# A change to a kernel

A Trainium2 kernel in raw Bass. Each change is traced through the code before it is run; then its result is given, and at the end why.

## The inputs

From the reference program:

~~~python
kernel_name = 'mk_xattn_seq_d4_seqx_r8_0dcd55'
~~~

The reference program's inputs, by name, type and shape:

~~~text
x: float32 [4, 256, 160]
ctx_2048: float32 [4, 256, 256]
fside_S_0: float32 [256]
L0_xattn_W_q: float32 [160, 160]
L0_xattn_W_k: float32 [256, 160]
L0_xattn_W_v: float32 [256, 160]
L0_xattn_W_k_ip: float32 [256, 160]
L0_xattn_W_v_ip: float32 [256, 160]
L0_xattn_W_out: float32 [160, 160]
L0_xattn_b_out: float32 [160]
L1_xattn_Wq: float32 [160, 160]
L1_xattn_Wk: float32 [256, 160]
L1_xattn_Wv: float32 [256, 160]
L1_xattn_Wk_ip: float32 [256, 160]
L1_xattn_Wv_ip: float32 [256, 160]
L1_xattn_Wout: float32 [160, 160]
L1_xattn_bout: float32 [160]
L2_xattn_Wq: float32 [160, 160]
L2_xattn_Wk: float32 [160, 256]
L2_xattn_Wv: float32 [160, 256]
L2_xattn_Wk_ip: float32 [160, 256]
L2_xattn_Wv_ip: float32 [160, 256]
L2_xattn_Wo: float32 [160, 160]
L2_xattn_bo: float32 [160]
L3_xattn_to_q_w: float32 [160, 160]
L3_xattn_to_k_w: float32 [256, 160]
L3_xattn_to_v_w: float32 [256, 160]
L3_xattn_to_k_object_w: float32 [256, 160]
L3_xattn_to_v_object_w: float32 [256, 160]
L3_xattn_to_k_others_w: float32 [256, 160]
L3_xattn_to_v_others_w: float32 [256, 160]
L3_xattn_to_k_ip_w: float32 [256, 160]
L3_xattn_to_v_ip_w: float32 [256, 160]
L3_xattn_to_out_w: float32 [160, 160]
L3_xattn_to_out_b: float32 [160]
~~~

## The kernel

This version passes the check below. Parts that the changes do not touch are left out, as marked.

~~~python
from contextlib import ExitStack
import concourse.bass as bass
from concourse import mybir
F32 = mybir.dt.float32
BF16 = mybir.dt.bfloat16
ACT = mybir.ActivationFunctionType
ALU = mybir.AluOpType
AX = mybir.AxisListType
P = 128
B, S, C, E, T = 4, 256, 160, 256, 256
H, D = 20, 8
NL = 4
SLOTS = NL * B
SCALE = float(D) ** -0.5
HALF = C // 2
QUADS = H // 4
NS = H // 2
NPROD = 6
ROWS = NPROD * D
QT = S // P
KT = T // P
EPS2 = 1e-24
SEGS = [
# ... lines 24 to 29 left out
PATTERN = [0, 1, 1, 2]
HROWS = [32, 32, 32, 64]
NIP0 = 4
def layer(s):
    return s // B
def batch(s):
    return s % B
def v_parts(l):
    segs = SEGS[l][:1] if l == 0 else SEGS[l]
    pairs = [(c, g) for c in range(KT) for g, (a, z) in enumerate(segs) if a < (c + 1) * P and z > c * P]
    return [pairs[i:i + 3] for i in range(0, len(pairs), 3)]
def t_rounds(l):
    units = H * HROWS[l] // P
    n = 3 if l < 3 else 4
    return [list(range(i, min(i + n, units))) for i in range(0, units, n)]
# ... lines 45 to 47 left out
def behind(s, h):
    if h >= 4:
        return (s, h - 4) if 0 <= s < SLOTS else None
    return (s - 1, H + h - 4) if s >= 1 and s - 1 not in (B - 1, SLOTS - 1) else None
def hops(s):
    at = [[] for _ in range(H)]
# ... lines 54 to 91 stand in the diff
    return [2, 3] if s < 2 * B else [2, 3, 7]
def exp_banks(s):
    return [0, 1, 7] if layer(s) == 1 else [0, 1]
class Plan:
    def __init__(self):
        self.hop, n, used = {}, 0, {5: 0, 6: 0}
        for s in range(FIRST, LAST + 1):
            for pos in hops(s):
                for key in pos:
                    bank = hop_banks(s)[n % len(hop_banks(s))]
# ... lines 102 to 108 left out
        self.unit, last, n = {}, {}, 0
        for a in range(SLOTS):
            for j in range(QUADS):
                for u in range(4):
                    banks = score_banks(a - 2 + (j + 2) // QUADS)
                    bank = banks[n % len(banks)]
# ... lines 115 to 117 left out
        self.st, last = {}, {}
        for n in range(SLOTS * H):
            banks = exp_banks(n // H)
            bank = banks[n % len(banks)]
            self.st[n] = (bank, last.get(bank))
            last[bank] = n
        self.st_on_7 = last[7]
        self.split, n = {}, 0
# ... lines 126 to 131 left out
def program(nc, t):
    plan = Plan()
    with ExitStack() as ctx:
        def sb(name, shape, dt=F32):
            return ctx.enter_context(nc.sbuf_tensor(name, shape, dt))
        def sem(name):
            return ctx.enter_context(nc.semaphore(name))
        bank = [ctx.enter_context(nc.psum_tensor(f"bank{i}", [P, 512], F32)) for i in range(8)]
        xT = sb("xT", [HALF, 2, B * S])
        ctxT = sb("ctxT", [P, 2, B * T])
        text = sb("text", [P, B * KT, E])
        wq = sb("wq", [HALF, NL, 2, C])
        wo = sb("wo", [HALF, NL, 2, C])
        bo = sb("bo", [HALF, NL, 2])
        wk = [sb(f"wk{l}", [P, len(SEGS[l]), 2, C]) for l in range(NL)]
        wv = [sb(f"wv{l}", [P, len(SEGS[l]), 2, C]) for l in range(NL)]
        spatial = sb("spatial", [P, QT])
# ... lines 149 to 154 left out
        ksplit = sb("ksplit", [HALF, 3, 2, T], BF16)
        qsplit = sb("qsplit", [HALF, 3, 2, S], BF16)
        rest = sb("rest", [HALF, 2 * T])
        negmax = sb("negmax", [P, 2, QT, 4 * H])
        maxrest = sb("maxrest", [P, QT, 4 * H])
        maxsplit = sb("maxsplit", [P, QT, 3, 4 * H], BF16)
        maxT = sb("maxT", [120, 2, S], BF16)
        probs = sb("probs", [P, 8, KT, S])
# ... lines 163 to 166 left out
        rsum = sb("rsum", [P, QT, H, 4])
        scaled = sb("scaled", [P, 12, 4, D])
        attn = sb("attn", [P, QT, C])
        attnT = sb("attnT", [HALF, 2, S])
        s_ip = sb("s_ip", [P, 4, QT, H, NIP0])
        norm2 = sb("norm2", [P, 2, QT, H])
        dots = sb("dots", [P, QT, H, NIP0])
# ... lines 174 to 179 left out
        ipprod = sb("ipprod", [P, NIP0, C])
        qfull = sb("qfull", [HALF, 2, S])
        kfull = sb("kfull", [HALF, 2, NTEXT])
        textip = sb("textip", [NTEXT, T])
# ... lines 184 to 189 stand in the diff
        q_dram = nc.dram_tensor("q_dram", [SLOTS, 3, 2, HALF * S], BF16).ap()
        m_dram = nc.dram_tensor("m_dram", [SLOTS, 240, S], BF16).ap()
        loaded_x = sem("loaded_x")
        loaded_ctx = [sem(f"loaded_ctx{b}") for b in range(B)]
        loaded_text = sem("loaded_text")
        loaded_wk = [sem(f"loaded_wk{l}") for l in range(NL)]
# ... lines 196 to 198 left out
        q_stored = sem("q_stored")
        m_stored = sem("m_stored")
        k_loaded = [sem(f"k_loaded{i}") for i in range(4)]
        q_loaded = [sem(f"q_loaded{i}") for i in range(4)]
# ... lines 203 to 209 stand in the diff
        o_full = sem("o_full")
        outT_ready = sem("outT_ready")
        y_full = sem("y_full")
        y_free = sem("y_free")
        hop_full = sem("hop_full")
        hop_taken = {5: sem("hop5_taken"), 6: sem("hop6_taken")}
        high_ready = sem("high_ready")
        rest_ready = sem("rest_ready")
        split_ready = sem("split_ready")
        maxsplit_ready = sem("maxsplit_ready")
        attn_ready = sem("attn_ready")
# ... lines 221 to 227 left out
        weights_ready = sem("weights_ready")
# ... lines 229 to 233 left out
        ones_ready = sem("ones_ready")
        dve_step = sem("dve_step")
        pool_step = sem("pool_step")
# ... lines 237 to 242 stand in the diff
            return bank[plan.hop[key][1]]
        def tr_view(l, key, units):
            r = HROWS[l]
            return hop_view(key)[:, 0:len(units) * P].rearrange("p (h r) -> p h r", r=r)
        def taken(eng, key):
            _, b, before = plan.hop[key]
            eng.wait_ge(hop_taken[b], before + 1)
        def last_values_hop(s):
            return ("V", s, len(v_parts(layer(s))) - 1)
        def st_count(s, h):
            return s * H + h + 1
# ... lines 254 to 260 left out
        def _(sp):
            def load(dst, name, done):
                sp.dma_start(dst, t[name]).then_inc(done, 16)
            load(wk[0][:], "wk0", loaded_wk[0])
            sp.dma_start(ctxT[:, :, 0:T], t["ctxT"][:, :, 0:T]).then_inc(loaded_ctx[0], 16)
            load(wq[:], "wq", loaded_x)
            load(xT[:], "xT", loaded_x)
            def load_later(s):
                if s == FIRST:
                    for b in range(1, B):
                        sp.dma_start(ctxT[:, :, b * T:(b + 1) * T], t["ctxT"][:, :, b * T:(b + 1) * T])\
                            .then_inc(loaded_ctx[b], 16)
# ... lines 273 to 288 left out
            for s in range(FIRST, LAST):
# ... lines 290 to 319 left out
                if s >= 1 and layer(s - 1) == NL - 1:
                    taken(sp, ("OUT", s - 1))
                    b = batch(s - 1)
                    sp.dma_start(t["out"][:, :, b * S:(b + 1) * S], xT[:, :, b * S:(b + 1) * S]).then_inc(out_stored, 16)
                if k < SLOTS:
                    sp.wait_ge(split_ready, plan.split[("Q", k)] + 1)
                    sp.dma_start(q_dram[k].rearrange("a h (p t) -> p (a h) t", p=HALF),
                                 qsplit[:].rearrange("p a h t -> p (a h) t")).then_inc(q_stored, 16)
# ... lines 328 to 332 left out
            sp.dma_start(t["out"][:, :, b * S:(b + 1) * S], xT[:, :, b * S:(b + 1) * S]).then_inc(out_stored, 16)
            sp.wait_ge(out_stored, 16 * B)
        @block.tensor
        def _(pe):
            mm = nc.tensor.matmul
            def begin(key):
                n, b, before = plan.hop[key]
                if before:
                    pe.wait_ge(hop_taken[b], before)
                if key == plan.first_on_6_after_text:
                    pe.wait_ge(y_free, B * H)
                return bank[b]
            def scores_for_max(a, j, u):
                qt, half = heads_of(u)
                n, b, last = plan.unit[(a, j, u)]
                if j == 0 and u == 0:
                    pe.wait_ge(k_loaded[batch(a)], k_loaded_count(a))
                    pe.wait_ge(q_loaded[batch(a)], 96 * (layer(a) + 1))
# ... lines 351 to 357 stand in the diff
                    ins = mm(out[:, i * T:(i + 1) * T],
                             qstack[r0:r0 + ROWS, batch(a), 2 * j + i, qt * P:(qt + 1) * P],
                             kstack[r0:r0 + ROWS, batch(a), 2 * j + i, :],
                             start=True, stop=True)
                ins.then_inc(s_full, 1)
            def scores_for_exp(s, h):
                if h == 0:
                    pe.wait_ge(m_loaded[batch(s)], 32 * (layer(s) + 1))
# ... lines 366 to 372 stand in the diff
                out = bank[b]
                for c in range(KT):
                    ins = mm(out[:, c * S:(c + 1) * S],
                             kstack[r0:r0 + rows, batch(s), h // 2, c * P:(c + 1) * P],
# ... lines 377 to 401 stand in the diff
                    pe.wait_ge(y_free, n - 1)
                elif n == 0:
                    pe.wait_ge(text_masked, 1)
                    pe.wait_ge(hop_taken[6], plan.hops_on_6_before_text)
                pe.wait_ge(probs_ready, st_count(s, h))
                out = bank[6 + n % 2]
                for qt in range(QT):
                    for c in range(KT):
# ... lines 410 to 421 stand in the diff
                if kind == "NORM":
                    pe.wait_ge(ones_ready, 1)
                    pe.wait_ge(ipsq_ready, 1)
                    out = begin(key)
# ... lines 426 to 450 stand in the diff
                    n = 3 * len(SEGS[l]) * H
                    for qt in range(QT):
                        flat = maxsplit[:, qt].rearrange("p a n -> p (a n)")
# ... lines 454 to 456 left out
                elif kind == "T":
                    _, _, n, qt = key
                    units = t_rounds(l)[n]
                    per = 4 * HROWS[l] // P
                    pe.wait_ge(outT_ready, s * QUADS + units[-1] // per + 1)
# ... lines 462 to 465 left out
                elif kind == "AT":
                    pe.wait_ge(attn_ready, s + 1)
                    out = begin(key)
                    for half in range(2):
# ... lines 470 to 479 stand in the diff
                    if s == 0:
                        pe.wait_ge(loaded_const, 16 * 6)
                    out = begin(key)
# ... lines 483 to 520 left out
                elif kind == "SEMT":
                    out = begin(key)
                    for c in range(KT):
                        ins = mm(out[:, c * S:(c + 1) * S], textip[:, c * P:(c + 1) * P], pfullT[:],
                                 start=True, stop=True)
# ... lines 526 to 532 stand in the diff
                        scores_for_exp(s, h)
                    if 0 <= a < SLOTS:
# ... lines 535 to 548 stand in the diff
        @block.scalar
        def _(act):
            def copy(out, in_, scale=None):
                if scale is None:
                    return nc.scalar.activation(out, in_, ACT.Copy)
# ... lines 554 to 561 stand in the diff
                    q = s * QUADS + h // 4
                    act.wait_ge(o_full, q - 1)
                    if q - 1 <= B * QUADS:
# ... lines 565 to 572 stand in the diff
                per = 4 * HROWS[l] // P
                if j == 0 and s >= 1:
                    last = t_rounds(layer(s - 1))
                    act.wait_ge(hop_full, full_of(("T", s - 1, len(last) - 1, QT - 1)))
                act.wait_ge(o_full, n + 1)
                copy(outT[:, per * j:per * (j + 1), :],
                     bank[4][:, 0:per * S].rearrange("p (u q) -> p u q", u=per)).then_inc(outT_ready, 1)
            def square_norm(s, h):
                n = s * H + h
                if h == 0 and s >= 2:
                    act.wait_ge(attn_ready, s - 1)
# ... lines 584 to 591 left out
            def image_exponentials(s):
                act.wait_ge(fused_ready, s + 1)
                nc.scalar.activation(fused[:, 2], fused[:, 1], ACT.Exp, scale=SCALE).then_inc(fexp_ready, 1)
            def hop(key):
                kind, s = key[0], key[1]
                l, b = layer(s), batch(s)
                n, hb, _ = plan.hop[key]
                src = bank[hb]
# ... lines 600 to 626 left out
                elif kind == "V":
                    act.wait_ge(hop_full, n + 1)
                    buf = vals[PATTERN[l]]
# ... lines 630 to 642 left out
                    ins.then_inc(hop_taken[hb], 1)
                elif kind == "VIP":
                    act.wait_ge(hop_full, n + 1)
                    if s >= 2 and key[2] == 0:
                        act.wait_ge(attn_ready, s - 1)
                    m = 3 if key[2] == 0 else 1
                    copy(v_ip[:, s % 2, 3 * key[2]:3 * key[2] + m, :],
                         src[:, 0:m * C].rearrange("p (n c) -> p n c", n=m)).then_inc(hop_taken[hb], 1)
                elif kind == "FULL":
                    act.wait_ge(hop_full, n + 1)
                    if b:
                        act.wait_ge(hop_full, full_of(("SEMT", s - 1)))
                    copy(textip[:, NTEXT:T], src[0:NTEXT, 0:T - NTEXT]).then_inc(textip_ready, 1)
# ... lines 656 to 660 left out
                    ins.then_inc(hop_taken[hb], 1)
                elif kind == "PT":
                    act.wait_ge(hop_full, n + 1)
                    copy(pfullT[:], src[0:NTEXT, 0:S]).then_inc(hop_taken[hb], 1)
                elif kind == "SEM":
                    act.wait_ge(hop_full, n + 1)
                    if b >= 2:
                        act.wait_ge(s_free, (s - 1) * 4 * QUADS)
                    copy(semq[:, s % 2], src[:], 0.5).then_inc(hop_taken[hb], 1)
# ... lines 670 to 676 stand in the diff
                if s == -1:
# ... lines 678 to 690 stand in the diff
                    if h == IP_EXP and s >= 1 and layer(s - 1) == 0:
                        image_exponentials(s - 1)
                    for key in keys:
                        hop(key)
                if s in (B - 1, SLOTS - 1):
                    take_out(s, QUADS - 1)
                    if layer(s) == 0:
                        for h in quad_heads(QUADS - 1):
                            square_norm(s, h)
# ... lines 700 to 716 stand in the diff
                    .rearrange("p (g e s) -> p s g e", g=len(SEGS[l]), e=2)[:, 2 * j:2 * j + 2, :, half]
                if l == 1 and j == 0 and u == 0:
                    taken(dve, ("SEM", a))
# ... lines 720 to 731 left out
                if l == 1:
                    lo = SEGS[1][1][0]
                    for i in range(2):
                        x = src[:, i, lo:T]
                        ins = nc.vector.tensor_tensor_reduce(
                            out=x, in0=x, in1=semq[:, a % 2, qt * T + lo:(qt + 1) * T], scale=-1.0,
                            scalar=3.0e38, op0=ALU.add, op1=ALU.min, accum_out=dst[:, i, 1:2])
                ins.then_inc(s_free, 1)
            def steer(s, h):
                n = s * H + h
                if h == 0:
# ... lines 743 to 753 stand in the diff
            def image_logits(s):
                flat = fused[:].rearrange("p i q h n -> p i (q h) n")
                line = fused[:].rearrange("p i q h n -> p i (q h n)")
# ... lines 757 to 764 left out
                tt(fused[:, 1], fused[:, 0], wide(fsum[:, 0]), ALU.subtract).then_inc(fused_ready, 1)
            def image_weights(s):
# ... lines 767 to 770 left out
                tt(fused[:, 0], fused[:, 2], wide(fsum[:, 2]), ALU.mult).then_inc(weights_ready, 1)
            def hop(key):
                kind, s = key[0], key[1]
                l, b = layer(s), batch(s)
                n, hb, before = plan.hop[key]
                src = bank[hb]
                if kind == "NORM":
                    dve.wait_ge(hop_full, n + 1)
                    nc.vector.tensor_scalar_max(ipn[:, 0].rearrange("p b n -> p (b n)"), src[:, 0:B * NIP0], EPS2)\
                        .then_inc(hop_taken[hb], 1)
                    dve.wait_ge(root_ready, 1)
                    link(nc.vector.reciprocal(ipn[:, 2], ipn[:, 1]))
                elif kind in ("K", "Q"):
                    i = plan.split[key]
                    dve.wait_ge(high_ready, i + 1)
                    if i:
                        dve.wait_ge(split_ready, i)
# ... lines 788 to 827 stand in the diff
                        x = xT[:, half, b * S:(b + 1) * S]
                        ins = stt(x, src[0:HALF, half * S:(half + 1) * S], bo[:, l, half:half + 1], x, ALU.add, ALU.add)
                    ins.then_inc(hop_taken[hb], 1)
                elif kind == "FULL":
# ... lines 832 to 834 left out
                    ts(fstat[:, 1], fstat[:, 0], SCALE, None, ALU.mult).then_inc(bias_ready, 1)
                    taken(dve, key)
                    link(nc.vector.reciprocal(fstat[:, 3], fstat[:, 2]))
# ... lines 838 to 843 stand in the diff
                for pattern, segs in patterns:
                    for c in range(KT):
                        for g in range(segs):
# ... lines 847 to 850 left out
            for b in range(B):
                dve.wait_ge(loaded_ctx[b], 16)
# ... lines 853 to 856 left out
            for s in range(FIRST, LAST + 1):
                at = hops(s)
# ... lines 859 to 861 left out
                if s == 0:
                    dve.wait_ge(loaded_text, 16)
                    odd = text[:].rearrange("p (b c) e -> p c b e", c=KT)[:, 1]
                    ts(odd, odd, segmask[:, 0, 1, 0:1], None, ALU.mult).then_inc(text_masked, 1)
# ... lines 866 to 877 stand in the diff
                            if h == step:
                                done(s - 1)
                if s == 7:
                    mark_segments(3, ((2, 4),))
        @block.gpsimd
        def _(pool):
            steps = [0]
            def link(ins):
                steps[0] += 1
                ins.then_inc(pool_step, 1)
                pool.wait_ge(pool_step, steps[0])
# ... lines 889 to 892 left out
            def lower_parts(key):
                kind, s = key[0], key[1]
                i = plan.split[key]
                pool.wait_ge(rest_ready, i + 1)
# ... lines 897 to 938 stand in the diff
def kernel(**inputs):
    import ml_dtypes
    import numpy as np
# ... lines 942 to 946 left out
    def rows(w):
# ... lines 948 to 974 left out
    for l in (0, 1, 3):
        marks = np.zeros((len(SEGS[l]), T), np.float32)
# ... lines 977 to 979 left out
        arrays[f"marks{PATTERN[l]}"] = np.tile(marks, (3, NS)).astype(ml_dtypes.bfloat16)
# ... lines 981 to 991 left out
~~~

## The check

Each version is built for the chip and then run in the instruction-level simulator with its race detector on. The run must end, and the outputs must be finite and agree with the reference within bounds. A version can fail by a data race, a semaphore race, a deadlock, NaN or inf, wrong values, a read of memory that it has not written, or a refusal by the build. The simulator fills memory that was never written with NaN and refuses most reads of bytes that still belong to an earlier tile.

## Change 1, to the kernel above

~~~diff
--- before.py
+++ after.py
@@ -54,38 +54,45 @@
     ahead, next2, following, now, last = [x if 0 <= x < SLOTS else None for x in (s + 3, s + 2, s + 1, s, s - 1)]
     def put(pos, *key):
         at[pos].append(key)
+    text = 0 <= s < B
     if next2 is not None and layer(next2) == 1:
         put(0, "PT", next2)
-        put(5, "SEM", next2)
-        put(6, "SEMT", next2)
+        put(6, "SEM", next2)
+        put(7, "SEMT", next2)
     if last is not None:
         late = [("T", last, n, qt) for n in range(1, len(t_rounds(layer(last)))) for qt in range(QT)]
         for i, key in enumerate(late):
-            put(3 + i, *key)
-        pos = (11 if s < B else 12) if layer(last) == 0 else 4 + len(late)
+            put((3 if layer(last) == 0 else 4) + i, *key)
+        pos = (12 if text else 14) if layer(last) == 0 else 7 + len(late)
         put(pos, "AT", last)
-        put(pos + 2, "OUT", last)
+        put(pos + (3 if text else 2), "OUT", last)
     if ahead is not None:
-        put(1, "K", ahead)
-        put(15, "Q", ahead)
-        if layer(ahead) == 1:
-            put(18, "FULL", ahead)
+        put(2 if text or s == B else 3, "K", ahead)
+        put(18 if text or s == B else 16, "Q", ahead)
     if s == -1:
         put(9, "NORM", 0)
     if following is not None:
-        for n in range(len(v_parts(layer(following)))):
-            put(7 + 7 * n, "V", following, n)
-        put(10, "M", following)
+        rounds = len(v_parts(layer(following)))
+        put(8 if text else 13, "V", following, 0)
+        if rounds > 1:
+            put(15, "V", following, 1)
+        put(11 if text else 12, "M", following)
         if layer(following) == 0:
-            put(12, "VIP", following, 0)
-            put(14, "VIP", following, 1)
+            put(13, "VIP", following, 0)
+            put(16, "VIP", following, 1)
     if now is not None:
-        put(16, "T", now, 0, 0)
-        put(17, "T", now, 0, 1)
+        put(16 if text else 17, "T", now, 0, 0)
+        put(19 if text else 18, "T", now, 0, 1)
+    if ahead is not None and layer(ahead) == 1:
+        put(19, "FULL", ahead)
     return at
+LONG = ("K", "Q", "OUT")
 SPLIT_MAXIMA = 8
-IP_NORMS, IP_ROOT, IP_LOGITS, IP_EXP, IP_WEIGHTS = 4, 6, 6, 8, 8
+IP_NORMS, IP_ROOT, IP_LOGITS, IP_EXP, IP_WEIGHTS = 5, 6, 7, 8, 9
 FIRST, LAST = -3, SLOTS
+def hops_at(step):
+    s = step // H
+    return hops(s)[step % H] if FIRST <= s <= LAST else []
 def hop_banks(s):
     return [5] if 0 <= s < B else [5, 6]
 def score_banks(s):
@@ -184,6 +191,7 @@
         pfull = sb("pfull", [P, 2, QT, NTEXT])
         fstat = sb("fstat", [P, 4, QT])
         pfullT = sb("pfullT", [NTEXT, S])
+        steered = sb("steered", [P, 2, KT * S])
         semq = sb("semq", [P, 2, QT * T])
         semk = sb("semk", [P, 3, KT * S])
         k_dram = nc.dram_tensor("k_dram", [SLOTS, 3, 2, HALF * T], BF16).ap()
@@ -203,7 +211,8 @@
         m_loaded = [sem(f"m_loaded{i}") for i in range(4)]
         out_stored = sem("out_stored")
         st_full = sem("st_full")
-        st_steered = sem("st_steered")
+        st_steered = [sem("even_steered"), sem("odd_steered")]
+        odd_copied = sem("odd_copied")
         probs_ready = sem("probs_ready")
         s_full = sem("s_full")
         s_free = sem("s_free")
@@ -237,6 +246,11 @@
         block = ctx.enter_context(nc.Block())
         def heads_of(unit):
             return unit // 2, unit % 2
+        def scores_left(eng, n):
+            if n // H // B == 1 and n % 2:
+                eng.wait_ge(odd_copied, (n - B * H) // 2 + 1)
+            else:
+                eng.wait_ge(probs_ready, n + 1)
         def full_of(key):
             return plan.hop[key][0] + 1
         def hop_view(key):
@@ -351,7 +365,7 @@
                 if last is not None:
                     pe.wait_ge(s_free, last + 1)
                 elif b == 7:
-                    pe.wait_ge(probs_ready, plan.st_on_7 + 1)
+                    scores_left(pe, plan.st_on_7)
                 r0 = 64 * half
                 out = bank[b]
                 for i in range(2):
@@ -366,7 +380,7 @@
                 n = s * H + h
                 b, last = plan.st[n]
                 if last is not None:
-                    pe.wait_ge(probs_ready, last + 1)
+                    scores_left(pe, last)
                 elif b == 7:
                     pe.wait_ge(y_free, B * H)
                 r0, rows = 64 * (h % 2), ROWS + 3 * len(SEGS[layer(s)])
@@ -377,25 +391,25 @@
                              qstack[r0:r0 + rows, batch(s), h // 2, :],
                              start=True, stop=True)
                 ins.then_inc(st_full, 1)
-            def values_product(s, j):
+            def values_product(s, j, part):
                 l = layer(s)
                 rows, buf = HROWS[l], vals[PATTERN[l]]
-                if j == 0:
+                if j == 0 and part == 0:
                     pe.wait_ge(vals_marked, 2 if l == 3 else 1)
                     taken(pe, last_values_hop(s))
                 pe.wait_ge(probs_ready, st_count(s, 4 * j + 3))
                 n = s * QUADS + j
-                if n:
+                if n and part == 0:
                     pe.wait_ge(outT_ready, n)
                 per = P // rows
-                for g in range(4 // per):
-                    for c in range(KT):
-                        for i in range(per):
-                            h = 4 * j + g * per + i
-                            ins = mm(bank[4][i * rows:(i + 1) * rows, g * S:(g + 1) * S],
-                                     buf[:, s % 2, c, h, :], probs[:, (s * H + h) % 8, c, :],
-                                     start=(c == 0), stop=(c == 1))
-                ins.then_inc(o_full, 1)
+                for c in ([part] if per == 4 else range(KT)):
+                    for i in (range(4) if per == 4 else range(2 * part, 2 * part + 2)):
+                        h, r = 4 * j + i, i % per
+                        ins = mm(bank[4][r * rows:(r + 1) * rows, i // per * S:(i // per + 1) * S],
+                                 buf[:, s % 2, c, h, :], probs[:, (s * H + h) % 8, c, :],
+                                 start=(c == 0), stop=(c == KT - 1))
+                if part == 1:
+                    ins.then_inc(o_full, 1)
             def text_product(s, h):
                 n = s * H + h
                 if n >= 2:
@@ -410,12 +424,43 @@
                         ins = mm(out[:, qt * E:(qt + 1) * E], probs[:, n % 8, c, qt * P:(qt + 1) * P],
                                  text[:, KT * batch(s) + c, :], start=(c == 0), stop=(c == KT - 1))
                 ins.then_inc(y_full, 1)
-            def project(out, w, src, cols):
-                for half in range(2):
+            def project(out, w, src, cols, halves):
+                for half in halves:
                     for k in range(2):
                         ins = mm(out[0:HALF, half * cols:(half + 1) * cols], w[:, k, half * HALF:(half + 1) * HALF],
                                  src[:, k, :], start=(k == 0), stop=(k == 1))
                 return ins
+            def long_hop(key, part):
+                kind, s = key[0], key[1]
+                l, b = layer(s), batch(s)
+                out = bank[plan.hop[key][1]]
+                if kind == "K":
+                    if part == 0:
+                        if l == 0:
+                            pe.wait_ge(loaded_ctx[b], 16)
+                        if b == 0:
+                            pe.wait_ge(loaded_wk[l], 16)
+                        begin(key)
+                    for g, (a, z) in enumerate(SEGS[l]):
+                        for e in range(2):
+                            ins = mm(out[0:HALF, part * T + a:part * T + z],
+                                     wk[l][:, g, e, part * HALF:(part + 1) * HALF],
+                                     ctxT[:, e, b * T + a:b * T + z], start=(e == 0), stop=(e == 1))
+                elif kind == "Q":
+                    if part == 0:
+                        if s == 0:
+                            pe.wait_ge(loaded_x, 16 * 2)
+                        if s >= B:
+                            taken(pe, ("OUT", s - B))
+                        begin(key)
+                    ins = project(out, wq[:, l], xT[:, :, b * S:(b + 1) * S], S, [part])
+                elif kind == "OUT":
+                    if part == 0:
+                        taken(pe, ("AT", s))
+                        begin(key)
+                    ins = project(out, wo[:, l], attnT[:], S, [part])
+                if part == 1:
+                    ins.then_inc(hop_full, 1)
             def hop(key):
                 kind, s = key[0], key[1]
                 l, b = layer(s), batch(s)
@@ -426,25 +471,6 @@
                     for e in range(2):
                         ins = mm(out[:, 0:B * NIP0], ones[:], ipsq[:, e].rearrange("p b n -> p (b n)"),
                                  start=(e == 0), stop=(e == 1))
-                elif kind == "K":
-                    if l == 0:
-                        pe.wait_ge(loaded_ctx[b], 16)
-                    if b == 0:
-                        pe.wait_ge(loaded_wk[l], 16)
-                    out = begin(key)
-                    for half in range(2):
-                        for g, (a, z) in enumerate(SEGS[l]):
-                            for e in range(2):
-                                ins = mm(out[0:HALF, half * T + a:half * T + z],
-                                         wk[l][:, g, e, half * HALF:(half + 1) * HALF],
-                                         ctxT[:, e, b * T + a:b * T + z], start=(e == 0), stop=(e == 1))
-                elif kind == "Q":
-                    if s == 0:
-                        pe.wait_ge(loaded_x, 16 * 2)
-                    if s >= B:
-                        taken(pe, ("OUT", s - B))
-                    out = begin(key)
-                    ins = project(out, wq[:, l], xT[:, :, b * S:(b + 1) * S], S)
                 elif kind == "M":
                     pe.wait_ge(maxsplit_ready, s + 1)
                     out = begin(key)[:].bitcast(BF16)
@@ -470,10 +496,6 @@
                         for qt in range(QT):
                             ins = nc.tensor.transpose(out[0:HALF, half * S + qt * P:half * S + (qt + 1) * P],
                                                       attn[:, qt, half * HALF:(half + 1) * HALF], ident[:])
-                elif kind == "OUT":
-                    taken(pe, ("AT", s))
-                    out = begin(key)
-                    ins = project(out, wo[:, l], attnT[:], S)
                 elif kind == "V":
                     if b == 0:
                         pe.wait_ge(loaded_w[l], 16)
@@ -526,7 +548,8 @@
                 ins.then_inc(hop_full, 1)
             for s in range(FIRST, LAST + 1):
                 exp = 0 <= s < SLOTS
-                for h, keys in enumerate(hops(s)):
+                at = hops(s)
+                for h in range(H):
                     j, u = divmod(h, 4)
                     a, k = score_quad(s, j)
                     if exp:
@@ -535,14 +558,24 @@
                         scores_for_max(a, k, u)
                     done = behind(s, h)
                     if done:
-                        if u == 1:
-                            values_product(done[0], done[1] // 4)
+                        if u in (1, 2):
+                            values_product(done[0], done[1] // 4, u - 1)
                         if layer(done[0]) == 0:
+                            for key in at[h][:-1]:
+                                hop(key)
+                            at[h] = at[h][-1:]
                             text_product(*done)
-                    for key in keys:
-                        hop(key)
+                    for key in at[h]:
+                        if key[0] in LONG:
+                            long_hop(key, 1)
+                        else:
+                            hop(key)
+                    for key in at[h + 1] if h + 1 < H else []:
+                        if key[0] in LONG:
+                            long_hop(key, 0)
                 if s in (B - 1, SLOTS - 1):
-                    values_product(s, QUADS - 1)
+                    for part in range(2):
+                        values_product(s, QUADS - 1, part)
                     if layer(s) == 0:
                         for h in quad_heads(QUADS - 1):
                             text_product(s, h)
@@ -554,8 +587,11 @@
                 return nc.scalar.activation(out, in_, ACT.Copy, scale=scale)
             def exponentials(s, h):
                 n = s * H + h
+                source = bank[plan.st[n][0]][:]
                 if layer(s) == 1:
-                    act.wait_ge(st_steered, n - B * H + 1)
+                    act.wait_ge(st_steered[h % 2], (n - B * H) // 2 + 1)
+                    if h % 2:
+                        source = steered[:, n // 2 % 2]
                 else:
                     act.wait_ge(st_full, n + 1)
                 if n >= 8 and h % 4 == 0:
@@ -565,8 +601,14 @@
                         act.wait_ge(y_full, 4 * (q - 1))
                     elif q - 2 < B * QUADS:
                         act.wait_ge(y_full, B * H)
-                nc.scalar.activation(probs[:, n % 8].rearrange("p c q -> p (c q)"), bank[plan.st[n][0]][:], ACT.Exp,
+                nc.scalar.activation(probs[:, n % 8].rearrange("p c q -> p (c q)"), source, ACT.Exp,
                                      scale=SCALE).then_inc(probs_ready, 1)
+            def copy_odd(s, h):
+                n = s * H + h
+                act.wait_ge(st_full, n + 1)
+                if n - 4 >= B * H:
+                    act.wait_ge(probs_ready, n - 3)
+                copy(steered[:, n // 2 % 2], bank[plan.st[n][0]][:]).then_inc(odd_copied, 1)
             def take_out(s, j):
                 l = layer(s)
                 n = s * QUADS + j
@@ -670,7 +712,8 @@
                 elif kind == "SEMT":
                     act.wait_ge(hop_full, n + 1)
                     if b == 3:
-                        act.wait_ge(st_steered, st_count(s - 3 - B, H - 1))
+                        for i in range(2):
+                            act.wait_ge(st_steered[i], (s - 2 - B) * H // 2)
                     copy(semk[:, s % 3], src[:], 0.5).then_inc(hop_taken[hb], 1)
             for s in range(FIRST, LAST + 1):
                 exp = 0 <= s < SLOTS
@@ -678,13 +721,21 @@
                     act.wait_ge(loaded_const, 16 * 6)
                 for h, keys in enumerate(hops(s)):
                     u = h % 4
-                    if exp:
+                    before, b_head = divmod(s * H + h - 1, H)
+                    if before in range(B, 2 * B) and b_head % 2:
+                        exponentials(before, b_head)
+                    if exp and layer(s) == 1 and h % 2:
+                        copy_odd(s, h)
+                    elif exp:
                         exponentials(s, h)
                     done = behind(s, h)
                     if done:
-                        if u == 1:
+                        if u == 2:
                             take_out(done[0], done[1] // 4)
                         if layer(done[0]) == 0:
+                            for key in keys[:-1]:
+                                hop(key)
+                            keys = keys[-1:]
                             square_norm(*done)
                     if h == IP_ROOT and s >= 1 and layer(s - 1) == 0:
                         image_roots(s - 1)
@@ -700,17 +751,21 @@
         @block.vector
         def _(dve):
             steps = [0]
-            def link(ins):
+            marks = {}
+            def mark(ins, name):
                 steps[0] += 1
                 ins.then_inc(dve_step, 1)
-                dve.wait_ge(dve_step, steps[0])
+                marks[name] = steps[0]
+            def marked(name):
+                dve.wait_ge(dve_step, marks[name])
+            def link(ins):
+                mark(ins, "link")
+                marked("link")
             tt, ts, stt = nc.vector.tensor_tensor, nc.vector.tensor_scalar, nc.vector.scalar_tensor_tensor
             def maxima(a, j, u):
                 qt, half = heads_of(u)
                 n, b, _ = plan.unit[(a, j, u)]
                 l = layer(a)
-                if j == 0 and u == 0 and a >= 2:
-                    dve.wait_ge(maxsplit_ready, a - 1)
                 dve.wait_ge(s_full, n + 1)
                 src = bank[b][:].rearrange("p (s t) -> p s t", s=2)
                 dst = negmax[:, a % 2, qt, 0:len(SEGS[l]) * H]\
@@ -743,11 +798,12 @@
                     taken(dve, ("SEMT", s))
                 dve.wait_ge(st_full, n + 1)
                 scores = bank[plan.st[n][0]][:]
-                tt(scores, scores, semk[:, s % 3], ALU.add).then_inc(st_steered, 1)
+                tt(scores, scores, semk[:, s % 3], ALU.add).then_inc(st_steered[0], 1)
             def wide(x):
                 return x.unsqueeze(3).broadcast_to([P, QT, H, NIP0])
             def image_norms(s):
                 dve.wait_ge(y_free, (s + 1) * H)
+                taken(dve, ("T", s, len(t_rounds(0)) - 1, QT - 1))
                 link(tt(nrm[:, 0], norm2[:, s % 2], rsum[:, :, :, 0], ALU.mult))
                 link(tt(nrm[:, 1], nrm[:, 0], rsum[:, :, :, 0], ALU.mult))
                 nc.vector.tensor_scalar_max(nrm[:, 2], nrm[:, 1], EPS2).then_inc(norm_ready, 1)
@@ -788,40 +844,6 @@
                     parts = (ksplit if kind == "K" else qsplit)[:].rearrange("p a h t -> p a (h t)")
                     left = rest[:]
                     tt(left, src[0:HALF], parts[:, 0], ALU.subtract).then_inc(hop_taken[hb], 1)
-                    taken(dve, key)
-                    nc.vector.tensor_copy(parts[:, 1], left).then_inc(rest_ready, 1)
-                elif kind == "T":
-                    _, _, rnd, qt = key
-                    dve.wait_ge(hop_full, n + 1)
-                    units = t_rounds(l)[rnd]
-                    per = P // HROWS[l]
-                    h0, h1 = units[0] * per, (units[-1] + 1) * per
-                    nh, g = h1 - h0, 1 if l == 0 else len(SEGS[l])
-                    view = tr_view(l, key, units)
-                    if rnd == 0 and qt == 0 and s:
-                        dve.wait_ge(hop_full, full_of(("AT", s - 1)))
-                    if l == 0:
-                        link(nc.vector.reciprocal(rsum[:, qt, h0:h1, 0], view[:, :, D]))
-                        tt(attn[:, qt, h0 * D:h1 * D].rearrange("p (h d) -> p h d", h=nh), view[:, :, 0:D],
-                           rsum[:, qt, h0:h1, 0:1].broadcast_to([P, nh, D]), ALU.mult)
-                        tt(dots[:, qt, h0:h1], view[:, :, 9:9 + NIP0],
-                           rsum[:, qt, h0:h1, 0:1].broadcast_to([P, nh, NIP0]), ALU.mult).then_inc(hop_taken[hb], 1)
-                    else:
-                        parts = view[:, :, 0:9 * g].rearrange("p h (g k) -> p h g k", k=9)
-                        link(nc.vector.reciprocal(rsum[:, qt, h0:h1, 0:g], parts[:, :, :, D]))
-                        if l == 1:
-                            link(ts(rsum[:, qt, h0:h1, 1], rsum[:, qt, h0:h1, 1], spatial[:, qt:qt + 1], None, ALU.mult))
-                        tt(scaled[:, 0:nh, 0:g], parts[:, :, :, 0:D],
-                           rsum[:, qt, h0:h1, 0:g].unsqueeze(3).broadcast_to([P, nh, g, D]), ALU.mult)\
-                            .then_inc(hop_taken[hb], 1)
-                        taken(dve, key)
-                        ins = nc.vector.tensor_reduce(attn[:, qt, h0 * D:h1 * D].rearrange("p (h d) -> p h d", h=nh),
-                                                      scaled[:, 0:nh, 0:g].rearrange("p h g d -> p h d g"),
-                                                      AX.X, ALU.add)
-                        if (rnd, qt) == (len(t_rounds(l)) - 1, QT - 1):
-                            ins.then_inc(attn_ready, 1)
-                        else:
-                            link(ins)
                 elif kind == "OUT":
                     dve.wait_ge(hop_full, n + 1)
                     for half in range(2):
@@ -838,6 +860,67 @@
                     for qt in range(QT):
                         ins = ts(pfull[:, 1, qt], pfull[:, 0, qt], fstat[:, 3, qt:qt + 1], None, ALU.mult)
                     ins.then_inc(pfull_ready, 1)
+            def middle_part(key):
+                parts = (ksplit if key[0] == "K" else qsplit)[:].rearrange("p a h t -> p a (h t)")
+                taken(dve, key)
+                nc.vector.tensor_copy(parts[:, 1], rest[:]).then_inc(rest_ready, 1)
+            def normalise(key, stage):
+                _, s, rnd, qt = key
+                l = layer(s)
+                n, hb, _ = plan.hop[key]
+                units = t_rounds(l)[rnd]
+                per = P // HROWS[l]
+                h0, h1 = units[0] * per, (units[-1] + 1) * per
+                nh, g = h1 - h0, 1 if l == 0 else len(SEGS[l])
+                view = tr_view(l, key, units)
+                parts = view[:, :, 0:9 * g].rearrange("p h (g k) -> p h g k", k=9)
+                if stage == 0:
+                    dve.wait_ge(hop_full, n + 1)
+                    mark(nc.vector.reciprocal(rsum[:, qt, h0:h1, 0:g], parts[:, :, :, D]), key)
+                elif stage == 1:
+                    marked(key)
+                    if rnd == 0 and qt == 0 and s:
+                        dve.wait_ge(hop_full, full_of(("AT", s - 1)))
+                    if l == 0:
+                        tt(attn[:, qt, h0 * D:h1 * D].rearrange("p (h d) -> p h d", h=nh), view[:, :, 0:D],
+                           rsum[:, qt, h0:h1, 0:1].broadcast_to([P, nh, D]), ALU.mult)
+                        tt(dots[:, qt, h0:h1], view[:, :, 9:9 + NIP0],
+                           rsum[:, qt, h0:h1, 0:1].broadcast_to([P, nh, NIP0]), ALU.mult).then_inc(hop_taken[hb], 1)
+                        return
+                    if l == 1:
+                        link(ts(rsum[:, qt, h0:h1, 1], rsum[:, qt, h0:h1, 1], spatial[:, qt:qt + 1], None, ALU.mult))
+                    if "scaled" in marks:
+                        marked("scaled")
+                    tt(scaled[:, 0:nh, 0:g], parts[:, :, :, 0:D],
+                       rsum[:, qt, h0:h1, 0:g].unsqueeze(3).broadcast_to([P, nh, g, D]), ALU.mult)\
+                        .then_inc(hop_taken[hb], 1)
+                elif l > 0:
+                    taken(dve, key)
+                    ins = nc.vector.tensor_reduce(attn[:, qt, h0 * D:h1 * D].rearrange("p (h d) -> p h d", h=nh),
+                                                  scaled[:, 0:nh, 0:g].rearrange("p h g d -> p h d g"),
+                                                  AX.X, ALU.add)
+                    if (rnd, qt) == (len(t_rounds(l)) - 1, QT - 1):
+                        ins.then_inc(attn_ready, 1)
+                    else:
+                        mark(ins, "scaled")
+            def split_maxima(a, stage):
+                n = len(SEGS[layer(a)]) * H
+                src, left = negmax[:, a % 2, :, 0:n], maxrest[:, :, 0:n]
+                flat = maxsplit[:].rearrange("p q a n -> p q (a n)")
+                part = [flat[:, :, p * n:(p + 1) * n] for p in range(3)]
+                if stage == 0:
+                    dve.wait_ge(s_free, (a + 1) * 4 * QUADS)
+                    if a:
+                        dve.wait_ge(hop_full, full_of(("M", a - 1)))
+                    mark(nc.vector.tensor_copy(part[0], src), "split")
+                    return
+                marked("split")
+                if stage == 1:
+                    mark(tt(left, src, part[0], ALU.subtract), "split")
+                elif stage == 2:
+                    mark(nc.vector.tensor_copy(part[1], left), "split")
+                else:
+                    tt(part[2], left, part[1], ALU.subtract).then_inc(maxsplit_ready, 1)
             dve.wait_ge(ones_ready, 1)
             def mark_segments(zeroed, patterns):
                 dve.wait_ge(vals_zeroed, zeroed)
@@ -866,12 +949,24 @@
                 for h, keys in enumerate(at):
                     j, u = divmod(h, 4)
                     a, k = score_quad(s, j)
-                    if 0 <= s < SLOTS and layer(s) == 1:
+                    if 0 <= s < SLOTS and layer(s) == 1 and h % 2 == 0:
                         steer(s, h)
                     if 0 <= a < SLOTS:
                         maxima(a, k, u)
+                    for stage in (2, 1, 0):
+                        for key in hops_at(s * H + h - stage):
+                            if key[0] == "T" and not 0 <= s * H + h - stage < B * H:
+                                normalise(key, stage)
+                            elif key[0] in ("K", "Q") and stage == 1:
+                                middle_part(key)
                     for key in keys:
-                        hop(key)
+                        if key[0] != "T":
+                            hop(key)
+                        elif 0 <= s < B:
+                            for stage in range(2):
+                                normalise(key, stage)
+                    if SPLIT_MAXIMA <= h < SPLIT_MAXIMA + 4 and 0 <= s + 1 < SLOTS:
+                        split_maxima(s + 1, h - SPLIT_MAXIMA)
                     if s >= 1 and layer(s - 1) == 0:
                         for step, done in ((IP_NORMS, image_norms), (IP_LOGITS, image_logits),
                                            (IP_WEIGHTS, image_weights)):
@@ -897,42 +992,42 @@
                 parts = (ksplit if kind == "K" else qsplit)[:].rearrange("p a h t -> p a (h t)")
                 nc.gpsimd.tensor_tensor(parts[:, 2], rest[:], parts[:, 1], ALU.subtract).then_inc(split_ready, 1)
             tt = nc.gpsimd.tensor_tensor
-            def image_sum(s):
-                pool.wait_ge(weights_ready, s + 1)
-                taken(pool, ("VIP", s, 1))
-                for qt in range(QT):
+            def steer(s, h):
+                n = s * H + h
+                if h == 1:
+                    taken(pool, ("SEMT", s))
+                i = (n - B * H) // 2
+                pool.wait_ge(odd_copied, i + 1)
+                scores = steered[:, n // 2 % 2]
+                tt(scores, scores, semk[:, s % 3], ALU.add).then_inc(st_steered[1], 1)
+            def image_sum(s, stage):
+                qt, add = divmod(stage, 2)
+                if stage == 0:
+                    pool.wait_ge(weights_ready, s + 1)
+                    taken(pool, ("VIP", s, 1))
+                if not add:
                     link(tt(ipprod[:].rearrange("p n (h d) -> p n h d", h=H),
                             v_ip[:, s % 2].rearrange("p n (h d) -> p n h d", h=H),
                             fused[:, 0, qt].rearrange("p h n -> p n h").unsqueeze(3).broadcast_to([P, NIP0, H, D]),
                             ALU.mult))
-                    link(tt(ipprod[:, 0:2], ipprod[:, 0:2], ipprod[:, 2:4], ALU.add))
-                    link(tt(ipprod[:, 0], ipprod[:, 0], ipprod[:, 1], ALU.add))
-                    ins = tt(attn[:, qt], ipprod[:, 0], attn[:, qt], ALU.add)
-                    if qt < QT - 1:
-                        link(ins)
-                ins.then_inc(attn_ready, 1)
-            def split_maxima(a):
-                n = len(SEGS[layer(a)]) * H
-                pool.wait_ge(s_free, (a + 1) * 4 * QUADS)
-                if a:
-                    pool.wait_ge(hop_full, full_of(("M", a - 1)))
-                src, left = negmax[:, a % 2, :, 0:n], maxrest[:, :, 0:n]
-                flat = maxsplit[:].rearrange("p q a n -> p q (a n)")
-                part = [flat[:, :, p * n:(p + 1) * n] for p in range(3)]
-                link(nc.gpsimd.tensor_copy(part[0], src))
-                link(nc.gpsimd.tensor_tensor(left, src, part[0], ALU.subtract))
-                link(nc.gpsimd.tensor_copy(part[1], left))
-                nc.gpsimd.tensor_tensor(part[2], left, part[1], ALU.subtract).then_inc(maxsplit_ready, 1)
+                    return
+                link(tt(ipprod[:, 0:2], ipprod[:, 0:2], ipprod[:, 2:4], ALU.add))
+                link(tt(ipprod[:, 0], ipprod[:, 0], ipprod[:, 1], ALU.add))
+                ins = tt(attn[:, qt], ipprod[:, 0], attn[:, qt], ALU.add)
+                if qt < QT - 1:
+                    link(ins)
+                else:
+                    ins.then_inc(attn_ready, 1)
             for s in range(FIRST, LAST + 1):
                 image = s >= 1 and layer(s - 1) == 0
-                for h, keys in enumerate(hops(s)):
-                    for key in keys:
+                for h in range(H):
+                    if 0 <= s < SLOTS and layer(s) == 1 and h % 2 == 1:
+                        steer(s, h)
+                    for key in hops_at(s * H + h - 2):
                         if key in plan.split:
                             lower_parts(key)
-                    if h == SPLIT_MAXIMA and 0 <= s + 1 < SLOTS:
-                        split_maxima(s + 1)
-                    if image and h == IP_WEIGHTS:
-                        image_sum(s - 1)
+                    if image and 0 <= h - IP_WEIGHTS < 4:
+                        image_sum(s - 1, h - IP_WEIGHTS)
                 if s == 6:
                     pool.wait_ge(o_full, B * QUADS)
                     nc.gpsimd.memset(vals_wide[:], 0.0).then_inc(vals_zeroed, 1)
~~~

### Trace

1. Hunks in order.
 - `hops`: positions of the PSUM hops (banks 5, 6) move; `LONG`, the `IP_*` constants and `hops_at` follow.
 - `steered` [P, 2, 512] F32 (4096 B per partition); `st_steered` becomes two semaphores; `odd_copied` is new; `scores_left` picks the release of banks 0, 1, 7.
 - PE: `values_product` in two parts (bank 4); K, Q, OUT become `long_hop` halves; hops are reordered around `text_product`.
 - ACT: `copy_odd`; odd layer 1 exponentials run one step late; `take_out` moves to u == 2.
 - DVE: `mark`/`marked`, `normalise`, `middle_part`, `split_maxima` moved in from Pool; `image_norms` gains a wait.
 - Pool: odd `steer`, `image_sum` in four stages, `lower_parts` two steps late.

2. Does a LONG key ever reach the PE's `hop`, which has lost those branches? The risky line is `for key in at[h][:-1]: hop(key)`, taken when `layer(done[0]) == 0`, so s = 0..3 (`behind` excludes s = 4, h < 4). Positions there: PT 0, K 2, T 3 and 4, SEM 6, SEMT 7, V 8, M 11, AT 12, VIP 13, OUT 15, VIP+T 16, Q 18, T+FULL 19. Only s = 3 could add V round 1 at 15, giving [OUT, V], which would break. `v_parts(1)`: layer 1 has two segments; semantic steering touches `src[:, i, lo:T]`, and `textip` is [NTEXT, T] with NTEXT on partitions, so at most 128. The SEGS lines are left out; with segments (0, NTEXT), (NTEXT, 256) there are at most three pairs, thus one round. On that reading, nothing LONG is in `[:-1]`.

3. Does part 0, issued at the end of step h-1, overtake a key that the plan counts earlier? It would if a LONG key stood second at its position. s = -1: 16 holds [Q, VIP]. s = 4: 18 holds [Q, T], with OUT at 16. s = 13: late T at 4..7, AT 11, OUT 13, giving [OUT, V]. K at 3 stands alone, since late T starts at 4. Q and OUT are put first each time. No LONG sits at 0, so `at[h + 1] if h + 1 < H` loses no half. `begin` runs in part 0, `hop_full` rises in part 1, and order is kept.

4. s = 4, h = 17..19, banks 5/6 alternating: T17, Q18, T18, FULL19. T18 on the PE needs T17 taken, which is `normalise` stage 1 at DVE h = 18. DVE then runs stage 0 of T18 before its Q hop. T18 shares a bank with T17, not Q, so the PE reaches it without Q taken. FULL needs Q taken, done later at DVE h = 18. No cycle.

5. Odd heads of layer 1. ACT order: h even runs `exponentials(before)` for the odd head, then the even one; h odd runs `copy_odd`. So `probs_ready` still rises in n order: 80; then 81, 82; ... 159 at s = 8, h = 0, before 160. First trip n = 81: `odd_copied` 1; Pool waits i + 1 = 1, adds `semk`, raises `st_steered[1]` to 1; ACT waits (81-80)//2+1 = 1. Middle n = 101: all waits are 11. Last n = 159: 40.

6. Slot reuse: `n // 2 % 2` gives n = 81 slot 0, 83 slot 1, 85 slot 0. `copy_odd(85)` waits `probs_ready >= 82`, the exponential of 81, which itself followed Pool's add. Pool operands are both SBUF; the Trainium skill's PSUM page forbids GpSimd only PSUM. ACT does the PSUM read. Every byte of the slot is written before Pool reads it.

7. Bank release: odd n waits `odd_copied`, even n waits `probs_ready >= n + 1`. The `st_on_7` case uses the same function. SEMT for s = 7 waits (7-2-4)*20//2 = 10 on both semaphores, all heads of s = 4; this equals the old 20.

8. `values_product`. Rows 32: part 0 does c = 0 for four heads in four quadrants; part 1 does c = 1 with start False. Only bank 4 holds these groups, so no foreign `start` clears them; the skill's PSUM page makes clearing per bank and quadrant. Rows 64: part 0 finishes heads 0, 1 in columns 0:256; part 1 does heads 2, 3 in 256:512, clearing bits of finished sums only. `o_full` rises once, in part 1; `take_out` moved to u == 2 with it. The quad of heads 0..3 needs exponential 3, run at h = 4; the PE uses it at h = 5.

9. ACT `take_out(s, 0)` at h = 6 waits for the last late T, at h = 7 in layer 3. Cycle? PE at h = 7 needs exponential h = 5 (two banks), already done, and T5 taken, which is DVE h = 6. `outT_ready` came at h = 2. No.

10. `split_maxima` on DVE. Quads of a end at step a-1, h = 7; stages run at 8..11. s = -1, a = 0: `s_free` 20. Each stage waits on its predecessor's mark. The removed `maxsplit_ready` wait guarded `negmax[a % 2]`; the last read of it is stage 1, waited for by stage 2 on the same engine before `maxima(a + 2)` writes. `maxsplit` is guarded by `full_of(("M", a - 1))`. PE's M at 11 or 12 waits for stage 3 at h = 11; OUT at DVE 11 is fed by the PE's OUT at 11, before M at 12. Closed.

11. `normalise`: reciprocal marked, then `marked(key)`. `scaled` written: `hop_taken`, then `taken` before the reduce. The next write waits `marked("scaled")`; after a slot's last reduce, which marks nothing, the first write of the next slot waits for AT of the former, itself after `attn_ready`. `attn` has the same guard. DVE completion is thus waited on, as the skill's VectorE page demands for read-after-write.

12. Image chain: late T of layer 0 at 3, 4; at s = 4 stage 1 lands at h = 5, before `image_norms`, whose new `taken` covers `dots` and `rsum`. Roots 6, logits 7, exp 8, weights 9, sum 9..12; AT at 12 or 14. Pool `steer(4, 9)` precedes `image_sum` stage 0 at h = 9, so ACT is not held in a loop. Every `ipprod` step is linked.

13. `rest`: DVE writes at h, `middle_part` at h+1 after `taken`, Pool at h+2 after `rest_ready`; the next K or Q waits `split_ready >= i`. Q(s+3) part 0 at 17 (or 15) waits OUT(s-1), taken at 15, 16 or 11. Closed.

14. Two things cannot be decided. The local name `marks` would shadow an outer `marks` if lines 847 to 850 use one; those lines are left out. The SBUF total, with 4096 B more, cannot be formed, since several tile declarations are left out.

15. No printed line leads to a failure. The riskiest new access is Pool's in-place add on `steered` against the next `copy_odd`, closed by `act.wait_ge(probs_ready, n - 3)`. The residual risk is space and the name, then the round count of step 2. The forecast is a pass.

Verdict before the run: it passes the check (chance of passing: 74 in 100).

### Result

The version passed the check.

## Why change 1 passed

A near version was refused by the build:

~~~text
ValueError: I-8813 (InstTensorTensor): ins[0], tensor 'bank7', is in PSUM, which the Pool engine (nc.gpsimd) cannot read or write, and the compiler refuses it. Issue this instruction on nc.vector or nc.scalar, or give it a tensor in SBUF
  line 1041, in kernel: program(nc, t)
  line 935, in program: @block.gpsimd
  line 982, in _: steer(s, h)
  line 959, in steer: tt(scores, scores, semk[:, s % 3], ALU.add).then_inc(st_steered, 1)
~~~

From that version to this one (the hunks that bear on the fault; 6 others are left out):

~~~diff
--- before.py
+++ after.py
@@ -192,4 +192,5 @@
         fstat = sb("fstat", [P, 4, QT])
         pfullT = sb("pfullT", [NTEXT, S])
+        steered = sb("steered", [P, 2, KT * S])
         semq = sb("semq", [P, 2, QT * T])
         semk = sb("semk", [P, 3, KT * S])
@@ -211,5 +212,6 @@
         out_stored = sem("out_stored")
         st_full = sem("st_full")
-        st_steered = sem("st_steered")
+        st_steered = [sem("even_steered"), sem("odd_steered")]
+        odd_copied = sem("odd_copied")
         probs_ready = sem("probs_ready")
         s_full = sem("s_full")
@@ -245,4 +247,9 @@
         def heads_of(unit):
             return unit // 2, unit % 2
+        def scores_left(eng, n):
+            if n // H // B == 1 and n % 2:
+                eng.wait_ge(odd_copied, (n - B * H) // 2 + 1)
+            else:
+                eng.wait_ge(probs_ready, n + 1)
         def full_of(key):
             return plan.hop[key][0] + 1
@@ -359,5 +366,5 @@
                     pe.wait_ge(s_free, last + 1)
                 elif b == 7:
-                    pe.wait_ge(probs_ready, plan.st_on_7 + 1)
+                    scores_left(pe, plan.st_on_7)
                 r0 = 64 * half
                 out = bank[b]
@@ -374,5 +381,5 @@
                 b, last = plan.st[n]
                 if last is not None:
-                    pe.wait_ge(probs_ready, last + 1)
+                    scores_left(pe, last)
                 elif b == 7:
                     pe.wait_ge(y_free, B * H)
@@ -578,6 +588,9 @@
             def exponentials(s, h):
                 n = s * H + h
+                source = bank[plan.st[n][0]][:]
                 if layer(s) == 1:
-                    act.wait_ge(st_steered, n - B * H + 1)
+                    act.wait_ge(st_steered[h % 2], (n - B * H) // 2 + 1)
+                    if h % 2:
+                        source = steered[:, n // 2 % 2]
                 else:
                     act.wait_ge(st_full, n + 1)
@@ -589,6 +602,12 @@
                     elif q - 2 < B * QUADS:
                         act.wait_ge(y_full, B * H)
-                nc.scalar.activation(probs[:, n % 8].rearrange("p c q -> p (c q)"), bank[plan.st[n][0]][:], ACT.Exp,
+                nc.scalar.activation(probs[:, n % 8].rearrange("p c q -> p (c q)"), source, ACT.Exp,
                                      scale=SCALE).then_inc(probs_ready, 1)
+            def copy_odd(s, h):
+                n = s * H + h
+                act.wait_ge(st_full, n + 1)
+                if n - 4 >= B * H:
+                    act.wait_ge(probs_ready, n - 3)
+                copy(steered[:, n // 2 % 2], bank[plan.st[n][0]][:]).then_inc(odd_copied, 1)
             def take_out(s, j):
                 l = layer(s)
@@ -702,5 +722,10 @@
                 for h, keys in enumerate(hops(s)):
                     u = h % 4
-                    if exp:
+                    before, b_head = divmod(s * H + h - 1, H)
+                    if before in range(B, 2 * B) and b_head % 2:
+                        exponentials(before, b_head)
+                    if exp and layer(s) == 1 and h % 2:
+                        copy_odd(s, h)
+                    elif exp:
                         exponentials(s, h)
                     done = behind(s, h)
@@ -765,4 +793,11 @@
                             scalar=3.0e38, op0=ALU.add, op1=ALU.min, accum_out=dst[:, i, 1:2])
                 ins.then_inc(s_free, 1)
+            def steer(s, h):
+                n = s * H + h
+                if h == 0:
+                    taken(dve, ("SEMT", s))
+                dve.wait_ge(st_full, n + 1)
+                scores = bank[plan.st[n][0]][:]
+                tt(scores, scores, semk[:, s % 3], ALU.add).then_inc(st_steered[0], 1)
             def wide(x):
                 return x.unsqueeze(3).broadcast_to([P, QT, H, NIP0])
@@ -911,17 +950,20 @@
                     j, u = divmod(h, 4)
                     a, k = score_quad(s, j)
+                    if 0 <= s < SLOTS and layer(s) == 1 and h % 2 == 0:
+                        steer(s, h)
                     if 0 <= a < SLOTS:
                         maxima(a, k, u)
-                    for back in (2, 1):
-                        for key in hops_at(s * H + h - back):
-                            if key[0] == "T":
-                                normalise(key, back)
-                            elif key[0] in ("K", "Q") and back == 1:
+                    for stage in (2, 1, 0):
+                        for key in hops_at(s * H + h - stage):
+                            if key[0] == "T" and not 0 <= s * H + h - stage < B * H:
+                                normalise(key, stage)
+                            elif key[0] in ("K", "Q") and stage == 1:
                                 middle_part(key)
                     for key in keys:
-                        if key[0] == "T":
-                            normalise(key, 0)
-                        else:
+                        if key[0] != "T":
                             hop(key)
+                        elif 0 <= s < B:
+                            for stage in range(2):
+                                normalise(key, stage)
                     if SPLIT_MAXIMA <= h < SPLIT_MAXIMA + 4 and 0 <= s + 1 < SLOTS:
                         split_maxima(s + 1, h - SPLIT_MAXIMA)
@@ -953,9 +995,10 @@
             def steer(s, h):
                 n = s * H + h
-                if h == 0:
+                if h == 1:
                     taken(pool, ("SEMT", s))
-                pool.wait_ge(st_full, n + 1)
-                scores = bank[plan.st[n][0]][:]
-                tt(scores, scores, semk[:, s % 3], ALU.add).then_inc(st_steered, 1)
+                i = (n - B * H) // 2
+                pool.wait_ge(odd_copied, i + 1)
+                scores = steered[:, n // 2 % 2]
+                tt(scores, scores, semk[:, s % 3], ALU.add).then_inc(st_steered[1], 1)
             def image_sum(s, stage):
                 qt, add = divmod(stage, 2)
@@ -978,8 +1021,8 @@
             for s in range(FIRST, LAST + 1):
                 image = s >= 1 and layer(s - 1) == 0
-                for h, keys in enumerate(hops(s)):
-                    if 0 <= s < SLOTS and layer(s) == 1:
+                for h in range(H):
+                    if 0 <= s < SLOTS and layer(s) == 1 and h % 2 == 1:
                         steer(s, h)
-                    for key in keys:
+                    for key in hops_at(s * H + h - 2):
                         if key in plan.split:
                             lower_parts(key)
~~~

The easiest place to break was the new Pool half of the steering. In the near version Pool's `steer` took `scores = bank[plan.st[n][0]][:]`. For n = 80, 80 % 3 = 2 picks bank 7 from `[0, 1, 7]`, and the build refused that operand: "tensor 'bank7', is in PSUM, which the Pool engine (nc.gpsimd) cannot read or write". The message states the rule, and the Trainium skill's PSUM page agrees.

Here DVE steers even heads in PSUM. For odd heads ACT runs `copy(steered[:, n // 2 % 2], bank[plan.st[n][0]][:])`, and Pool adds `semk` into `steered`, with both operands in SBUF.

The detour keeps its order. Pool waits `odd_copied` at i + 1, and ACT's exponential waits `st_steered[h % 2]`. A slot is refilled only after `act.wait_ge(probs_ready, n - 3)`: for n = 85 that is 82, the exponential of n = 81, which used the same slot. The PE refills an odd head's bank after `odd_copied`, through `scores_left`. Running `exponentials(before, b_head)` first at the next even step keeps `probs_ready` rising in head order, so the counts in `values_product` still hold. Splitting `st_steered` gives each semaphore one incrementing engine.

On a chip. No chip run of this version is shown, and a pass in the simulator leaves that open.

The trace in hindsight. The forecast was right. Step 6 decided it, with steps 5 and 7: Pool's operands are in SBUF, and slots, counts and bank releases recompute as written. One phrase is false. Step 12: "Every `ipprod` step is linked": the last add, which reads `ipprod[:, 0]`, has `ins.then_inc(attn_ready, 1)` and no link. The next slot's write is ordered through `attn_ready`, AT, the `full_of(("AT", s - 1))` wait and `weights_ready`. Step 2's single V round rested on the left-out `SEGS`, step 10's quad positions on the left-out `score_quad`, though the printed `score_banks` call agrees. The pass settles the doubts over space, the name `marks` and the round count for the check.

To carry over. When elementwise work on matmul scores moves to the Pool engine, check that every operand is in SBUF; if another engine copies it out of PSUM first, recheck the copy buffer's reuse wait, the bank's release wait and the order of the shared counter.
